# A change to a kernel

A Trainium2 kernel in raw Bass. Each change is traced through the code before it is run; then its result is given, and at the end why.

## The inputs

The reference program's inputs, by name, type and shape:

~~~text
x: float32 [32, 128, 2048]
itok_B_1_7: int32 [32]
itok_B_1_14: int32 [32]
L0_cond_weight: float32 [2048, 2048]
L0_cond_bias: float32 [2048]
L0_cond_lora_a_weights: float32 [8, 16, 2048]
L0_cond_lora_b_weights: float32 [8, 2048, 16]
L0_cond_scaling_factors: float32 [8]
L1_cond_weight: float32 [16, 2048, 2048]
~~~

## The kernel

This version passes the check below. Parts that the changes do not touch are left out, as marked.

~~~python
from contextlib import ExitStack
import concourse.bass as bass
from concourse import mybir
F32 = mybir.dt.float32
F32R = mybir.dt.float32r
I32 = mybir.dt.int32
ALU = mybir.AluOpType
P = 128
NB = 32
T = 16
HT = 8
G = 4
NG = 4
NQ = 8
NA = 8
RANK = 16
NW = 16
C1 = 4
NU = 8
K = 7
LORA_K = (2, 3, 5, 6)
NRAW = 8
NWS = 4
NOST = 4
LB0 = 3
MM = 0.2267
LEAD = 8.0
SAVE_AFTER = 5
def plan_blocks():
    blocks = []
    held = []
    for g in range(NG):
        for k in range(K):
            if k in (2, 5):
                blocks.append(("LA", g, 1 if k == 2 else 3))
            late = []
            for o in range(HT):
                blocks.append(("W", g, k, o))
                if held:
                    blocks += held
                    held = []
                if k == 6:
                    late.append(("LB", g, k, o))
                    if o:
                        blocks.append(late.pop(0))
            if k in (0, 4):
                blocks.append(("LA", g, 0 if k == 0 else 2))
            held += late
        for h in range(2):
            for kc in range(C1):
                for u in range(NU):
                    for j in range(3):
                        blocks.append(("S", g, h, kc, u, j))
                        if held:
                            blocks += held
                            held = []
    return blocks
COST = {"W": 24 * MM, "LA": 16 * MM, "LB": 0.24}
LORA_COST = 0.24
def raws_of(kind, index):
# ... lines 61 to 68 left out
                [("w0", o + HT, 0), ("w0", o, 0)],
                [("scratch", 1, o), ("w0", o, 1)],
                [("w0", o + HT, 0), ("w0", o + HT, 1)]][k]
    if kind == "X":
        g, k, b = index
        b11, b21, b12, b22 = (("x", g, h, b, i) for h in range(2) for i in range(2))
        return [[b11],
# ... lines 76 to 91 left out
def saved(kind, index):
    return (kind == "W" and index[0] == 0 and index[1] in (1, 4, 5, 6)) or (kind == "X" and index[1] == 1)
def pool_steps(kind, index):
    if kind == "W":
        g, k, o = index
        steps = []
        if g == 0:
            steps = {1: ["sub"], 4: ["sub"], 5: ["sub"], 6: ["add"]}.get(k, [])
        if k in (0, 3) or (g == 0 and k in (4, 6)):
            steps = steps + ["eye"]
        return steps
    if kind == "X":
        return {1: ["sub", "add"], 3: ["sub"], 4: ["sub"], 6: ["sub"]}.get(index[1], [])
    if kind == "LA":
        return {2: ["neg"], 3: ["add"]}.get(index[1], [])
    if kind == "S":
        g, h, kc, u, j = index
        return ["eye2"] if u // 2 == kc else []
    return []
def program(nc, xt, a0, w0, w1, bt, bias, row, col, seq, half, scal, eye, out):
    blocks = plan_blocks()
    at = {b: n for n, b in enumerate(blocks)}
    ts, te, now = [], [], 0.0
# ... lines 115 to 120 left out
    slot_of = {b: n for n, b in enumerate(slots)}
    def slot_done(n):
        b = slots[n]
        return at[b[:5] + (2,)] if b[0] == "S" and b[5] == 1 else at[b]
    def half_of(g, k):
        return (g + k) % 2
    def unit_of(g, s):
        return (HT * ((g + 1) % 2) if s < HT else HT * (g % 2)) + s % HT
    def half_done(g, k):
        if k >= 2:
            return at["LA", g, (k - 2) // 2] if k in (2, 6) else at["W", g, k - 2, HT - 1]
        if g == 0:
            return None
        return at["S", g - 1, 1, C1 - 1, 3 if k == 0 else NU - 1, 2]
    def y_done(g, h, u):
        if h == 1:
            return at["S", g, 0, C1 - 1, u, 2]
        return at["W", g, 6 if u >= 4 else 5, HT - 1]
    splits = []
# ... lines 140 to 142 left out
    for g in range(NG):
        for k in range(K):
            n = half_done(g, k)
            need = ts[at["LA", g, 1 if k == 2 else 3] if k in (2, 5) else at["W", g, k, 0]]
            free = te[n] if n is not None else -42.0 + 42.0 * k
            for b in range(G):
                key = free + 0.3 + (need - free) * (b + 0.2) / 4.6
                splits.append((key, need, "X", (g, k, b)))
        for h in range(2):
            for u in range(NU):
# ... lines 153 to 163 left out
                splits.append((need - 16.0 + q, need, "BS", (g, i, q)))
    splits.sort()
    number = {(kind, *index): n for n, (_, _, kind, index) in enumerate(splits)}
    place, prior, landed, raws = [], [], [], {}
    owner = [None] * NRAW
    fills = [0] * NRAW
    saves, save_count = {}, [0] * NRAW
    pool_no, pool_total = {}, 0
    for n, (_, _, kind, index) in enumerate(splits):
        raws[n] = []
        for what in raws_of(kind, index):
# ... lines 175 to 185 left out
        for step, what in enumerate(pool_steps(kind, index)):
# ... lines 187 to 190 left out
        for i, (r, what) in enumerate(raws[n]):
# ... lines 192 to 194 left out
    for g in range(NG):
        for k in range(1, K):
            for o in range(HT):
                for part in range(2 if k in (4, 6) else 1):
                    count += 1
                    ev_no[g, k, o, part] = count
    def out_no(g, h, kc, b):
        return ((g * 2 + h) * C1 + kc) * G + b
    with ExitStack() as ctx:
        def sb(name, shape, dt=F32):
            return ctx.enter_context(nc.sbuf_tensor(name, shape, dt))
        def sem(name):
            return ctx.enter_context(nc.semaphore(name))
        ops = sb("ops", [P, 2 * HT, 2, 512], F32R)
        cb = sb("cb", [P, 4, HT, 512])
        ws = sb("ws", [P, NWS, 2, 1024], F32R)
        raw = sb("raw", [P, NRAW, 1024])
        bs = sb("bs", [P, 2, 2, 1024], F32R)
        lows = sb("lows", [P, G * P], F32R)
        ost = sb("ost", [P, NOST, 512])
        eye_s = sb("eye_s", [P, P])
        bias_s = sb("bias_s", [P, T])
        sorted_f = sb("sorted_f", [P, 3, NB])
        order_i = sb("order_i", [1, 5, NB], I32)
        mask = sb("mask", [P, NB])
        part_s = sb("part_s", [P, NB])
        half_s = sb("half_s", [P, NB])
        scal_s = sb("scal_s", [P, NA])
        first = cb[:, 3].rearrange("p o n -> p (o n)")
        wide = first[0:NB, 0:3 * P].rearrange("p (k n) -> p k n", k=3)
        table = first[0:NB, 384:387]
        row_f, same = first[0:NB, 400:432], first[0:NB, 432:464]
        earlier, key = first[0:NB, 464:496], first[0:NB, 496:528]
        odd, base = first[0:NB, 528:560], first[0:NB, 560:592]
        put, ones = first[0:NB, 592:624], first[0:NB, 624:656]
        key_col, rank = first[0:NB, 656:657], first[0:NB, 658:659]
        odd_i = first[0:NB, 660:692].bitcast(I32)
        row_i, col_i = first[0:NB, 704:736].bitcast(I32), first[0:NB, 736:738].bitcast(I32)
        seq_s = first[0:NB, 768:768 + 4 * NB]
        places, index_row, below, diag = (seq_s[:, NB * i:NB * i + NB] for i in range(4))
        index_col = first[0:NB, 900:901]
        bank = [ctx.enter_context(nc.psum_tensor(f"acc{i}", [P, 512], F32)) for i in range(8)]
        acca = bank[7]
        s_const = sem("s_const")
        s_eye = sem("s_eye")
        s_ids = sem("s_ids")
        s_ones = sem("s_ones")
        s_key = sem("s_key")
        s_count = sem("s_count")
        s_put = sem("s_put")
        s_order = sem("s_order")
        s_mask = sem("s_mask")
        s_raw = [sem(f"s_raw{i}") for i in range(NRAW)]
        s_save = [sem(f"s_save{i}") for i in range(NRAW)]
        s_pool = sem("s_pool")
        s_dadd = sem("s_dadd")
        s_hi = sem("s_hi")
        s_lo = sem("s_lo")
# ... lines 253 to 258 left out
        w0_sums = nc.dram_tensor("w0_sums", (4, HT, P, 1024), F32).ap()
        x_sums = nc.dram_tensor("x_sums", (NG, G, P, 1024), F32).ap()
        sum_of = {1: 0, 4: 1, 5: 2, 6: 3}
        def raw_tile(n, i):
            kind, index = splits[n][2:4]
            t = raw[:, place[raws[n][i][0]], :]
            if kind == "BS":
                return t[0:2 * RANK]
            return t[:, 0:512] if kind == "LA" else t
        def cube(g, h, u):
            return cb[:, 2 * h + u // 4, 2 * u % HT:2 * u % HT + 2, :]
        def bank_of(b):
            if b[0] in ("W", "LB"):
                _, g, k, o = b
                return bank[o % 4] if k == 6 else bank[4 + (HT * k + o) % 3]
            return None
        def l1_bank(h, kc, b):
            return bank[(0 if (h * C1 + kc) % 2 else 4) + b]
        scalar_tasks, vector_tasks, stores = [], [], []
        for n, (key_, _, kind, index) in enumerate(splits):
            scalar_tasks.append((key_, n, "hi", index))
            vector_tasks.append((key_ + 1.2, n, "lo", index))
            if n in dadd_no:
                vector_tasks.append((key_ - 0.5, n, "dadd", index))
        vector_tasks.append((10.0, 0, "mask", None))
        for g in range(NG):
            for i in range(2):
                vector_tasks.append((te[at["LA", g, 2 * i + 1]] + 0.2, 2 * g + i, "low", None))
# ... lines 287 to 300 left out
        scalar_tasks.sort(key=lambda t: t[:2])
        vector_tasks.sort(key=lambda t: t[:2])
        stores.sort()
        def load_order(eng, what, q):
            top = (NB, NW, NA, 2)[what]
            lo, hi = (G * q, G * q + G) if what < 3 else (2 * q + 1, 2 * q + 2)
            _, values = nc.values_load_multi_w_load_instructions(
                order_i[0:1, what, lo:hi], engines=[eng.engine], min_val=0, max_val=top - 1)
            return values
        def load_flags(eng, what, top):
            _, values = nc.values_load_multi_w_load_instructions(
                order_i[0:1, what, 0:T], engines=[eng.engine], min_val=0, max_val=top)
            return values
        block = ctx.enter_context(nc.Block())
        @block.sync
        def _(eng):
            registers = {}
            def order(q, what):
                if (what, q) not in registers:
                    registers.pop((what, q - 4 if what == 0 else q - 2), None)
                    registers[what, q] = load_order(eng, what, q)
                return registers[what, q]
            eng.dma_start(row_i, row).then_inc(s_ids, 16)
            eng.dma_start(col_i, col).then_inc(s_ids, 16)
            eng.dma_start(first[0:NB, 768:768 + 4 * NB + 5], seq).then_inc(s_ids, 16)
            eng.dma_start(eye_s[:], eye).then_inc(s_eye, 16)
            def store(i, where):
                g, h, kc, b = where
                batch = order(2 * g + h, 0)[b]
                eng.wait_ge(s_ev1, i + 1)
                eng.dma_start(out[bass.ds(batch, 1), :, kc * 512:(kc + 1) * 512].rearrange("a p n -> (a p) n"),
                              ost[:, i % NOST, :]).then_inc(s_out[i % NOST], 16)
            def save(n):
                kind, index = splits[n][2:4]
                r, _ = saves[n]
                if n in dadd_no:
                    eng.wait_ge(s_dadd, dadd_no[n])
                else:
                    eng.wait_ge(s_pool, pool_no[n, len(pool_steps(kind, index)) - 1])
                dst = w0_sums[sum_of[index[1]], index[2]] if kind == "W" else x_sums[index[0], index[2]]
                eng.dma_start(dst, raw[:, place[r], :]).then_inc(s_save[place[r]], 16)
            stored, waiting, ordered = 0, [], False
            for r in range(len(place)):
                n, i, what = split_of[r]
                while waiting and raws[waiting[0]][-1][0] + SAVE_AFTER <= r:
                    save(waiting.pop(0))
                if prior[r] is not None:
                    m, j, _ = split_of[prior[r]]
                    while stored < len(stores) and stores[stored][0] <= splits[m][0]:
                        store(*stores[stored][1:])
                        stored += 1
                    kind, index = splits[m][2:4]
                    if j + 1 < len(raws[m]):
                        if m in dadd_no and j == 1:
                            eng.wait_ge(s_dadd, dadd_no[m])
                        else:
                            eng.wait_ge(s_pool, pool_no[m, j])
                    else:
                        eng.wait_ge(s_lo, m + 1)
                        if m in saves:
                            eng.wait_ge(s_save[place[r]], saves[m][1])
                if what[0] not in ("w0", "scratch", "t2") and not ordered:
                    ordered = True
                    eng.wait_ge(s_order, 4)
                dst, done = raw[:, place[r], :], s_raw[place[r]]
                if what[0] == "w0":
                    eng.dma_start(dst, w0[what[1], what[2]]).then_inc(done, 16)
                elif what[0] == "scratch":
                    eng.dma_start(dst, w0_sums[sum_of[what[1]], what[2]]).then_inc(done, 16)
                elif what[0] == "t2":
                    eng.dma_start(dst, x_sums[what[1], what[2]]).then_inc(done, 16)
                elif what[0] == "x":
                    _, g, h, b, ih = what
                    src = xt[bass.ds(order(2 * g + h, 0)[b], 1), ih].rearrange("a p n -> (a p) n")
                    eng.dma_start(dst, src).then_inc(done, 16)
                elif what[0] == "a0":
                    _, g, h, ih = what
                    for b in range(G):
                        src = a0[bass.ds(order(2 * g + h, 2)[b], 1), ih].rearrange("a p n -> (a p) n")
                        eng.dma_start(dst[:, P * b:P * b + P], src).then_inc(done, 16)
                elif what[0] == "bt":
                    _, g, k, q = what
                    h, oh = k // 2, k % 2
                    for b in range(2):
                        src = bt[bass.ds(order(2 * g + h, 2)[2 * q + b], 1), :, oh * 1024:(oh + 1) * 1024]
                        eng.dma_start(dst[RANK * b:RANK * (b + 1)], src.rearrange("a r n -> (a r) n"))\
                            .then_inc(done, 16)
                else:
                    _, g, h, kc, u, j = what
                    q = 2 * g + h
                    src = w1[bass.ds(order(q, 1)[j + (j > 0)], 1), kc, u].rearrange("a p n -> (a p) n")
                    cond = {"cond": order(q, 3)[0], "cond_hint": False} if j == 2 else {}
                    eng.dma_start(dst, src, **cond).then_inc(done, 16)
                if r == 3:
                    eng.dma_start(half_s[:], half).then_inc(s_const, 16)
                    eng.dma_start(scal_s[:], scal).then_inc(s_const, 16)
                    eng.dma_start(bias_s[:], bias).then_inc(s_const, 16)
                if n in saves and i + 1 == len(raws[n]):
                    waiting.append(n)
            for i in range(stored, len(stores)):
                store(*stores[i][1:])
            for k in range(NOST):
                eng.wait_ge(s_out[k], 16 * (NB * C1 // NOST))
        @block.gpsimd
        def _(eng):
            eng.memset(ones, 1.0).then_inc(s_ones, 1)
            eng.wait_ge(s_eye, 16)
            for n, (_, _, kind, index) in enumerate(splits):
                steps = pool_steps(kind, index)
                for i, step in enumerate(steps):
                    if step in ("sub", "add"):
                        for j in range(2):
                            if not (i and j == 0):
                                r = raws[n][i + j][0]
                                eng.wait_ge(s_raw[place[r]], landed[r])
                        if i:
                            eng.wait_ge(s_pool, pool_no[n, i - 1])
                        a, b = raw_tile(n, i), raw_tile(n, i + 1)
                        eng.tensor_tensor(b, b, a, ALU.subtract if step == "sub" else ALU.add).then_inc(s_pool, 1)
                        continue
                    r = raws[n][-1][0]
                    t = raw_tile(n, len(raws[n]) - 1)
                    if i:
                        eng.wait_ge(s_pool, pool_no[n, i - 1])
                    else:
                        eng.wait_ge(s_raw[place[r]], landed[r])
                    if step == "eye":
                        v = t[:, P * index[2]:P * index[2] + P]
                        eng.tensor_tensor(v, v, eye_s[:], ALU.add).then_inc(s_pool, 1)
                    elif step == "neg":
                        eng.tensor_scalar(t, t, -1.0, None, ALU.mult).then_inc(s_pool, 1)
                    else:
                        c = 2 * index[3] % 4
                        for s2 in range(2):
                            v = t[:, 512 * s2 + P * (c + s2):512 * s2 + P * (c + s2) + P]
                            ins = eng.tensor_tensor(v, v, eye_s[:], ALU.add)
                        ins.then_inc(s_pool, 1)
        def a_view(n):
            return ws[:, n % NWS, 0, :].rearrange("p (t n) -> p t n", t=HT)
        def split_views(n):
# ... lines 441 to 447 left out
                k = unit_of(g, 2 * u)
                v, hi, lo = cube(g, h, u), ops[:, k:k + 2, 0, :], ops[:, k:k + 2, 1, :]
                return [(v, hi)], [(v, hi, lo)]
            t = raw_tile(n, len(raws[n]) - 1)
            if kind == "X":
                g, k, b = index
                i = HT * half_of(g, k)
# ... lines 455 to 465 left out
        def _(eng):
            for _, n, what, index in scalar_tasks:
                if what == "ev1":
                    g, h, kc, b = index
                    if n >= NOST:
                        eng.wait_ge(s_out[n % NOST], 16 * (n // NOST))
                    eng.wait_ge(s_mm, at["S", g, h, kc, NU - 1, max(0, b - 1)] + 1)
                    eng.copy(ost[:, n % NOST, :], l1_bank(h, kc, b)[:]).then_inc(s_ev1, 1)
                    continue
                if what == "ev0":
                    g, k, o, _ = index
                    if g:
                        eng.wait_ge(s_lo, number["Y", g - 1, 0, o // 2] + 1)
                    else:
                        eng.wait_ge(s_order, 4)
                    eng.wait_ge(s_mm, at["W", g, k, o] + 1)
                    eng.copy(cb[:, 0, o, :], bank_of(("W", g, k, o))[:]).then_inc(s_v, 1)
                    continue
                kind = splits[n][2]
                if n in dadd_no:
                    eng.wait_ge(s_dadd, dadd_no[n])
                elif pool_steps(kind, index):
                    eng.wait_ge(s_pool, pool_no[n, len(pool_steps(kind, index)) - 1])
                elif raws[n]:
                    r = raws[n][-1][0]
                    eng.wait_ge(s_raw[place[r]], landed[r])
                if kind in ("W", "LA", "S"):
                    m = slot_of[(kind,) + index]
                    if m >= NWS:
                        eng.wait_ge(s_mm, slot_done(m - NWS) + 1)
                elif kind == "X":
                    m = half_done(*index[:2])
                    if m is not None:
                        eng.wait_ge(s_mm, m + 1)
                elif kind == "Y":
                    g, h, u = index
                    eng.wait_ge(s_mm, y_done(g, h, u) + 1)
                    final = ((g, 2, 2 * u + 1, 0), (g, 4, 2 * u - HT + 1, 1),
                             (g, 6, 2 * u + 1, 0), (g, 6, 2 * u - HT + 1, 1))[2 * h + u // 4]
                    eng.wait_ge(s_ev0, ev_no[final])
                elif kind == "BS":
                    g, i, q = index
                    if i >= 2:
                        eng.wait_ge(s_mm, at["W", g, LORA_K[i - 2], HT - 1] + 1)
                    elif g:
                        eng.wait_ge(s_mm, at["LB" if i else "W", g - 1, LORA_K[i + 2], HT - 1] + 1)
                for src, hi in split_views(n)[0]:
                    ins = eng.copy(hi, src)
                ins.then_inc(s_hi, 1)
        @block.vector
        def _(eng):
            eng.wait_ge(s_ids, 48)
            eng.tensor_copy(row_f, row_i).then_inc(s_key, 1)
            eng.tensor_copy(table[:, 1:3], col_i).then_inc(s_key, 1)
            eng.tensor_copy(table[:, 0:1], index_col).then_inc(s_key, 1)
            eng.wait_ge(s_key, 3)
            eng.tensor_scalar(same, row_f, table[:, 1:2], None, ALU.is_equal).then_inc(s_key, 1)
            eng.scalar_tensor_tensor(out=base, in0=row_f, scalar=float(NB), in1=index_row,
                                     op0=ALU.mult, op1=ALU.add).then_inc(s_key, 1)
            eng.tensor_copy(wide, table.unsqueeze(2).to_broadcast([NB, 3, P])).then_inc(s_key, 1)
            eng.wait_ge(s_key, 4)
            eng.tensor_tensor(earlier, same, below, ALU.mult).then_inc(s_key, 1)
            eng.wait_ge(s_count, 1)
            counted = acca[0:NB, 0:2 * NB]
            eng.tensor_copy(odd_i, counted[:, NB:2 * NB]).then_inc(s_key, 1)
            eng.wait_ge(s_key, 8)
            eng.tensor_scalar(odd_i, odd_i, 1, None, ALU.bitwise_and).then_inc(s_key, 1)
            eng.tensor_copy(key, counted[:, NB:2 * NB]).then_inc(s_key, 1)
            eng.wait_ge(s_key, 10)
            eng.tensor_tensor(key, key, odd_i, ALU.subtract).then_inc(s_key, 1)
            eng.wait_ge(s_key, 11)
            eng.tensor_tensor(key, counted[:, 0:NB], key, ALU.subtract).then_inc(s_key, 1)
            eng.wait_ge(s_key, 12)
            eng.tensor_scalar(key, key, 1.5, -2048.0, ALU.is_gt, ALU.mult).then_inc(s_key, 1)
            eng.wait_ge(s_key, 13)
            eng.tensor_tensor(key, key, base, ALU.add).then_inc(s_key, 1)
            eng.wait_ge(s_key, 14)
            eng.tensor_tensor(odd, key, diag, ALU.mult).then_inc(s_key, 1)
            eng.wait_ge(s_key, 15)
            eng.tensor_reduce(key_col, odd, mybir.AxisListType.X, ALU.add).then_inc(s_key, 1)
            eng.wait_ge(s_key, 16)
            eng.tensor_scalar(same, key, key_col[:, 0:1], None, ALU.is_lt).then_inc(s_key, 1)
            eng.wait_ge(s_key, 17)
            eng.tensor_reduce(rank, same, mybir.AxisListType.X, ALU.add).then_inc(s_key, 1)
            eng.wait_ge(s_key, 18)
            eng.tensor_scalar(put, places, rank[:, 0:1], None, ALU.is_equal).then_inc(s_key, 1)
            eng.wait_ge(s_put, 1)
            eng.tensor_copy(sorted_f[:].rearrange("p k b -> p (k b)"), acca[:, 0:3 * NB]).then_inc(s_order, 1)
            eng.wait_ge(s_order, 1)
            eng.tensor_copy(order_i[:, 0:3, :], sorted_f[0:1]).then_inc(s_order, 1)
            pairs = sorted_f[0:1, 1, :].rearrange("p (q two) -> p q two", two=2)
            eng.tensor_tensor(order_i[:, 3, 0:T], pairs[:, :, 0], pairs[:, :, 1], ALU.not_equal)\
                .then_inc(s_order, 1)
            eng.wait_ge(s_order, 3)
            eng.tensor_scalar(order_i[:, 4, 0:T], order_i[:, 3, 0:T], -3.0, 3.0, ALU.mult, ALU.add)\
                .then_inc(s_order, 1)
            idsb_f = sorted_f[:, 2, :]
            for _, n, what, index in vector_tasks:
                if what == "mask":
                    eng.wait_ge(s_const, 48)
                    eng.tensor_scalar(mask[:], idsb_f, 0.0, scal_s[:, 0:1], ALU.is_equal, ALU.mult)\
                        .then_inc(s_mask, 1)
                    for a in range(1, NA):
                        eng.tensor_scalar(part_s[:], idsb_f, float(a), scal_s[:, a:a + 1], ALU.is_equal,
                                          ALU.mult).then_inc(s_mask, 1)
                        eng.wait_ge(s_mask, 2 * a)
                        eng.tensor_tensor(mask[:], mask[:], part_s[:], ALU.add).then_inc(s_mask, 1)
                        eng.wait_ge(s_mask, 2 * a + 1)
                    eng.tensor_tensor(mask[:], mask[:], half_s[:], ALU.mult).then_inc(s_mask, 1)
                    eng.wait_ge(s_mask, 2 * NA)
                    continue
                if what == "dadd":
                    eng.wait_ge(s_pool, pool_no[n, 0])
                    r = raws[n][2][0]
                    eng.wait_ge(s_raw[place[r]], landed[r])
                    a, b = raw_tile(n, 1), raw_tile(n, 2)
                    eng.tensor_tensor(b, b, a, ALU.add).then_inc(s_dadd, 1)
# ... lines 583 to 605 left out
                if what == "ev0":
# ... lines 607 to 640 left out
                    else:
                        ins = eng.scalar_tensor_tensor(out=c22, in0=acc, scalar=hi_bias, in1=c22,
                                                       op0=ALU.add, op1=ALU.add)
                    ins.then_inc(s_ev0, 1)
                    continue
                eng.wait_ge(s_hi, n + 1)
                for src, hi, lo in split_views(n)[1]:
                    ins = eng.tensor_tensor(lo, src, hi, ALU.subtract) if hi is not None else eng.tensor_copy(lo, src)
                ins.then_inc(s_lo, 1)
        @block.tensor
        def _(eng):
            eng.wait_ge(s_ones, 1)
            eng.wait_ge(s_key, 7)
            eng.matmul(acca[0:NB, 0:NB], ones, same, start=True, stop=True)
            eng.matmul(acca[0:NB, NB:2 * NB], ones, earlier, start=True, stop=True).then_inc(s_count, 1)
            eng.wait_ge(s_key, 19)
            for k in range(3):
                ins = eng.matmul(acca[:, NB * k:NB * (k + 1)], wide[:, k, :], put, start=True, stop=True)
            ins.then_inc(s_put, 1)
            eng.wait_ge(s_order, 4)
            differ, turned = load_flags(eng, 3, 1), load_flags(eng, 4, 3)
            for blk in blocks:
                if blk[0] == "LA":
                    _, g, i = blk
                    k = (0, 2, 4, 5)[i]
                    n, h = slot_of[blk], HT * half_of(g, k)
                    eng.wait_ge(s_lo, number[blk] + 1)
                    if i % 2:
                        eng.wait_ge(s_lo, max(number["X", g, k, b] for b in range(G)) + 1)
                    elif i == 0 and g:
                        eng.wait_ge(s_ev1, out_no(g - 1, 1, 2, 3) + 1)
                    elif i == 2:
                        eng.wait_ge(s_low, 4 * g + 2)
                    for t in range(HT):
                        for w in range(2):
                            ins = eng.matmul(acca[:], a_view(n)[:, t, :], ops[:, h + t, w, :],
                                             start=(i % 2 == 0 and t == 0 and w == 0),
                                             stop=(i % 2 == 1 and t == HT - 1 and w == 1))
                    ins.then_inc(s_mm, 1)
                elif blk[0] == "W":
                    _, g, k, o = blk
                    n, h, acc = slot_of[blk] % NWS, HT * half_of(g, k), bank_of(blk)[:]
                    if o == 0 and k not in (2, 5):
                        eng.wait_ge(s_lo, max(number["X", g, k, b] for b in range(G)) + 1)
                    eng.wait_ge(s_lo, number[blk] + 1)
                    if k == 6:
                        if o >= 4:
# ... lines 688 to 699 left out
                    for t in range(HT):
                        wh, wl = ws[:, n, 0, P * t:P * t + P], ws[:, n, 1, P * t:P * t + P]
                        xh, xl = ops[:, h + t, 0, :], ops[:, h + t, 1, :]
                        eng.matmul(acc, wh, xh, start=(t == 0), stop=False)
                        eng.matmul(acc, wh, xl, start=False, stop=False)
                        if t == HT - 1 and k in (2, 3, 5):
                            i = LORA_K.index(k)
                            if o == 0:
                                eng.wait_ge(s_lo, max(number["BS", g, i, q] for q in range(2)) + 1)
                                eng.wait_ge(s_low, 4 * g + 2 * (i // 2) + 2)
                            for q in range(2):
# ... lines 711 to 713 left out
                        ins = eng.matmul(acc, wl, xh, start=False, stop=(t == HT - 1))
                    ins.then_inc(s_mm, 1)
                elif blk[0] == "LB":
                    _, g, k, o = blk
                    acc = bank_of(blk)[:]
                    if o == 0:
                        eng.wait_ge(s_lo, max(number["BS", g, 3, q] for q in range(2)) + 1)
                    eng.wait_ge(s_ev0, ev_no[g, 6, o, 0])
                    for q in range(2):
# ... lines 723 to 726 left out
                else:
# ... lines 728 to 743 left out
                    for s2 in range(2):
# ... lines 745 to 752 left out
                        for b in ((0, 1), (2,), (3,))[j]:
# ... lines 754 to 758 left out
                            ins = eng.matmul(acc, yl, wh, start=False, stop=end)
                    ins.then_inc(s_mm, 1)
def kernel(x, itok_B_1_7, itok_B_1_14, L0_cond_weight, L0_cond_bias, L0_cond_lora_a_weights,
           L0_cond_lora_b_weights, L0_cond_scaling_factors, L1_cond_weight):
# ... lines 763 to 765 left out
    c = np.ascontiguousarray
    x = np.asarray(x)
    at = np.arange(NB)
    quad, lane = at // G, at % G
    places = np.where(lane < 2, 2 * quad + lane, NB // 2 + 2 * quad + lane - 2)
    arrays = {
        "xt": c(x.reshape(NB, P, 2, HT, P).transpose(0, 2, 4, 3, 1)).reshape(NB, 2, P, HT * P),
# ... lines 773 to 776 left out
        .reshape(NW, C1, NU, P, 1024),
        "bt": c(np.asarray(L0_cond_lora_b_weights).transpose(0, 2, 1)),
        "bias": c(np.asarray(L0_cond_bias).reshape(T, P).T),
        "row": c(np.broadcast_to(np.asarray(itok_B_1_14).reshape(1, NB), (NB, NB))),
        "col": c(np.stack([np.asarray(itok_B_1_14), np.asarray(itok_B_1_7)], axis=1)),
        "seq": c(np.hstack([np.tile(places, (NB, 1)), np.tile(at, (NB, 1)), at[:, None] < at[None, :],
                            np.eye(NB), np.tile(at[:, None], (1, 5))]).astype(np.float32)),
        "half": c((np.arange(P)[:, None] % 32 // RANK == np.arange(NB)[None, :] % 2).astype(np.float32)),
        "scal": c(np.broadcast_to(np.asarray(L0_cond_scaling_factors).reshape(1, NA), (P, NA))),
        "eye": np.eye(P, dtype=np.float32),
    }
    nc = bacc.Bacc("TRN2", target_bir_lowering=False, num_devices=1, dynamic_dma_scratch_size=1024)
    aps = {name: nc.dram_tensor(name, a.shape, mybir.dt.from_np(a.dtype), kind="ExternalInput").ap()
           for name, a in arrays.items()}
    o = nc.dram_tensor("out", (NB, P, T * P), F32, kind="ExternalOutput").ap()
# ... lines 792 to 795 left out
~~~

## The check

Each version is built for the chip and then run in the instruction-level simulator with its race detector on. The run must end, and the outputs must be finite and agree with the reference within bounds. A version can fail by a data race, a semaphore race, a deadlock, NaN or inf, wrong values, a read of memory that it has not written, or a refusal by the build. The simulator fills memory that was never written with NaN and refuses most reads of bytes that still belong to an earlier tile. The race detector takes semaphore waits and drains, with what follows from them, as order. Queue order serves between TensorE's matmuls and transposes, except in the row-tile case below; on another engine it does not order a compute instruction's write after an earlier compute instruction's read, whatever the distance. It also counts as data races, when nothing orders them, two engines on one PSUM bank and 32-partition quadrant, reads included; two matmuls from different row tiles of one tiling mode into one bank and quadrant; and two Pool instructions in which different Q7 cores both read or both write the same 16 partitions, the cores being counted from each operand's start partition. A wait on an engine's compute instruction covers its earlier compute instructions. Most reads of SBUF or PSUM bytes last written under another tensor's name are refused, padding included.

## Change 1, to the kernel above

~~~diff
--- before.py
+++ after.py
@@ -23,6 +23,9 @@
 NWS = 4
 NOST = 4
 LB0 = 3
+IDS = 5 * NB + 3
+STEP = 2048.0
+WARM = 11
 MM = 0.2267
 LEAD = 8.0
 SAVE_AFTER = 5
@@ -69,6 +72,8 @@
                 [("w0", o + HT, 0), ("w0", o, 0)],
                 [("scratch", 1, o), ("w0", o, 1)],
                 [("w0", o + HT, 0), ("w0", o + HT, 1)]][k]
+    if kind == "XH":
+        return [("x", 0, 0, index[1], 0)] if index[0] == 0 else []
     if kind == "X":
         g, k, b = index
         b11, b21, b12, b22 = (("x", g, h, b, i) for h in range(2) for i in range(2))
@@ -108,7 +113,7 @@
         g, h, kc, u, j = index
         return ["eye2"] if u // 2 == kc else []
     return []
-def program(nc, xt, a0, w0, w1, bt, bias, row, col, seq, half, scal, eye, out):
+def program(nc, xt, a0, w0, w1, bt, bias, ids, half, scal, eye, out):
     blocks = plan_blocks()
     at = {b: n for n, b in enumerate(blocks)}
     ts, te, now = [], [], 0.0
@@ -146,6 +151,9 @@
             need = ts[at["LA", g, 1 if k == 2 else 3] if k in (2, 5) else at["W", g, k, 0]]
             free = te[n] if n is not None else -42.0 + 42.0 * k
             for b in range(G):
+                if g == k == 0:
+                    splits += [(-42.0 + b, need, "XH", (0, b)), (-38.0 + b, need, "XH", (1, b))]
+                    continue
                 key = free + 0.3 + (need - free) * (b + 0.2) / 4.6
                 splits.append((key, need, "X", (g, k, b)))
         for h in range(2):
@@ -164,6 +172,10 @@
                 splits.append((need - 16.0 + q, need, "BS", (g, i, q)))
     splits.sort()
     number = {(kind, *index): n for n, (_, _, kind, index) in enumerate(splits)}
+    def x_split(g, k, part=1):
+        if g == k == 0:
+            return max(number["XH", part, b] for b in range(G))
+        return max(number["X", g, k, b] for b in range(G))
     place, prior, landed, raws = [], [], [], {}
     owner = [None] * NRAW
     fills = [0] * NRAW
@@ -214,25 +226,25 @@
         ost = sb("ost", [P, NOST, 512])
         eye_s = sb("eye_s", [P, P])
         bias_s = sb("bias_s", [P, T])
-        sorted_f = sb("sorted_f", [P, 3, NB])
+        sorted_f = sb("sorted_f", [P, NB])
         order_i = sb("order_i", [1, 5, NB], I32)
         mask = sb("mask", [P, NB])
         part_s = sb("part_s", [P, NB])
         half_s = sb("half_s", [P, NB])
         scal_s = sb("scal_s", [P, NA])
         first = cb[:, 3].rearrange("p o n -> p (o n)")
-        wide = first[0:NB, 0:3 * P].rearrange("p (k n) -> p k n", k=3)
-        table = first[0:NB, 384:387]
-        row_f, same = first[0:NB, 400:432], first[0:NB, 432:464]
-        earlier, key = first[0:NB, 464:496], first[0:NB, 496:528]
-        odd, base = first[0:NB, 528:560], first[0:NB, 560:592]
-        put, ones = first[0:NB, 592:624], first[0:NB, 624:656]
-        key_col, rank = first[0:NB, 656:657], first[0:NB, 658:659]
-        odd_i = first[0:NB, 660:692].bitcast(I32)
-        row_i, col_i = first[0:NB, 704:736].bitcast(I32), first[0:NB, 736:738].bitcast(I32)
-        seq_s = first[0:NB, 768:768 + 4 * NB]
-        places, index_row, below, diag = (seq_s[:, NB * i:NB * i + NB] for i in range(4))
-        index_col = first[0:NB, 900:901]
+        wide = first[0:NB, 0:P]
+        ids_i = first[0:NB, 128:128 + IDS].bitcast(I32)
+        ids_f = first[0:NB, 384:384 + IDS]
+        row_f, index_row = ids_f[:, 0:NB + 1], ids_f[:, NB + 1:2 * NB + 2]
+        index_col, id14_col = ids_f[:, 2 * NB + 1:2 * NB + 2], ids_f[:, NB:NB + 1]
+        id7_col = ids_f[:, 2 * NB + 2:2 * NB + 3]
+        sides = ids_f[:, 2 * NB + 3:4 * NB + 3].rearrange("p (s n) -> p s n", s=2)
+        places = ids_f[:, 4 * NB + 3:5 * NB + 3]
+        near = first[0:NB, 640:704].rearrange("p (s n) -> p s n", s=2)
+        base, pair, key = (first[0:NB, c:c + NB + 1] for c in (704, 740, 776))
+        below, put, ones = (first[0:NB, c:c + NB] for c in (812, 844, 876))
+        rank, odd_i = first[0:NB, 908:909], first[0:NB, 912:912 + NB + 1].bitcast(I32)
         bank = [ctx.enter_context(nc.psum_tensor(f"acc{i}", [P, 512], F32)) for i in range(8)]
         acca = bank[7]
         s_const = sem("s_const")
@@ -244,6 +256,7 @@
         s_put = sem("s_put")
         s_order = sem("s_order")
         s_mask = sem("s_mask")
+        s_first = [sem(f"s_first{b}") for b in range(G)]
         s_raw = [sem(f"s_raw{i}") for i in range(NRAW)]
         s_save = [sem(f"s_save{i}") for i in range(NRAW)]
         s_pool = sem("s_pool")
@@ -280,7 +293,7 @@
             vector_tasks.append((key_ + 1.2, n, "lo", index))
             if n in dadd_no:
                 vector_tasks.append((key_ - 0.5, n, "dadd", index))
-        vector_tasks.append((10.0, 0, "mask", None))
+        vector_tasks.append((20.0, 0, "mask", None))
         for g in range(NG):
             for i in range(2):
                 vector_tasks.append((te[at["LA", g, 2 * i + 1]] + 0.2, 2 * g + i, "low", None))
@@ -301,9 +314,9 @@
         scalar_tasks.sort(key=lambda t: t[:2])
         vector_tasks.sort(key=lambda t: t[:2])
         stores.sort()
-        def load_order(eng, what, q):
+        def load_order(eng, what, q, first=0, last=G):
             top = (NB, NW, NA, 2)[what]
-            lo, hi = (G * q, G * q + G) if what < 3 else (2 * q + 1, 2 * q + 2)
+            lo, hi = (G * q + first, G * q + last) if what < 3 else (2 * q + 1, 2 * q + 2)
             _, values = nc.values_load_multi_w_load_instructions(
                 order_i[0:1, what, lo:hi], engines=[eng.engine], min_val=0, max_val=top - 1)
             return values
@@ -320,9 +333,7 @@
                     registers.pop((what, q - 4 if what == 0 else q - 2), None)
                     registers[what, q] = load_order(eng, what, q)
                 return registers[what, q]
-            eng.dma_start(row_i, row).then_inc(s_ids, 16)
-            eng.dma_start(col_i, col).then_inc(s_ids, 16)
-            eng.dma_start(first[0:NB, 768:768 + 4 * NB + 5], seq).then_inc(s_ids, 16)
+            eng.dma_start(ids_i, ids).then_inc(s_ids, 16)
             eng.dma_start(eye_s[:], eye).then_inc(s_eye, 16)
             def store(i, where):
                 g, h, kc, b = where
@@ -339,7 +350,7 @@
                     eng.wait_ge(s_pool, pool_no[n, len(pool_steps(kind, index)) - 1])
                 dst = w0_sums[sum_of[index[1]], index[2]] if kind == "W" else x_sums[index[0], index[2]]
                 eng.dma_start(dst, raw[:, place[r], :]).then_inc(s_save[place[r]], 16)
-            stored, waiting, ordered = 0, [], False
+            stored, waiting, ordered, batches = 0, [], False, []
             for r in range(len(place)):
                 n, i, what = split_of[r]
                 while waiting and raws[waiting[0]][-1][0] + SAVE_AFTER <= r:
@@ -350,6 +361,8 @@
                         store(*stores[stored][1:])
                         stored += 1
                     kind, index = splits[m][2:4]
+                    if kind == "XH":
+                        m = number["XH", 1, index[1]]
                     if j + 1 < len(raws[m]):
                         if m in dadd_no and j == 1:
                             eng.wait_ge(s_dadd, dadd_no[m])
@@ -361,7 +374,7 @@
                             eng.wait_ge(s_save[place[r]], saves[m][1])
                 if what[0] not in ("w0", "scratch", "t2") and not ordered:
                     ordered = True
-                    eng.wait_ge(s_order, 4)
+                    eng.wait_ge(s_order, 1)
                 dst, done = raw[:, place[r], :], s_raw[place[r]]
                 if what[0] == "w0":
                     eng.dma_start(dst, w0[what[1], what[2]]).then_inc(done, 16)
@@ -369,6 +382,17 @@
                     eng.dma_start(dst, w0_sums[sum_of[what[1]], what[2]]).then_inc(done, 16)
                 elif what[0] == "t2":
                     eng.dma_start(dst, x_sums[what[1], what[2]]).then_inc(done, 16)
+                elif what[0] == "x" and splits[n][2] == "XH":
+                    b = what[3]
+                    batches.append(load_order(eng, 0, 0, b, b + 1)[0])
+                    src = xt[bass.ds(batches[b], 1), 0].rearrange("a p n -> (a p) n")
+                    eng.dma_start(dst[:, 0:512], src[:, 0:512]).then_inc(done, 16)
+                    if b == G - 1:
+                        for c in range(G):
+                            src = xt[bass.ds(batches[c], 1), 0].rearrange("a p n -> (a p) n")
+                            late = raw[:, place[raws[number["XH", 0, c]][0][0]], 512:1024]
+                            eng.dma_start(late, src[:, 512:1024]).then_inc(s_first[c], 16)
+                        registers[0, 0] = batches
                 elif what[0] == "x":
                     _, g, h, b, ih = what
                     src = xt[bass.ds(order(2 * g + h, 0)[b], 1), ih].rearrange("a p n -> (a p) n")
@@ -391,7 +415,7 @@
                     src = w1[bass.ds(order(q, 1)[j + (j > 0)], 1), kc, u].rearrange("a p n -> (a p) n")
                     cond = {"cond": order(q, 3)[0], "cond_hint": False} if j == 2 else {}
                     eng.dma_start(dst, src, **cond).then_inc(done, 16)
-                if r == 3:
+                if r == 14:
                     eng.dma_start(half_s[:], half).then_inc(s_const, 16)
                     eng.dma_start(scal_s[:], scal).then_inc(s_const, 16)
                     eng.dma_start(bias_s[:], bias).then_inc(s_const, 16)
@@ -448,6 +472,13 @@
                 k = unit_of(g, 2 * u)
                 v, hi, lo = cube(g, h, u), ops[:, k:k + 2, 0, :], ops[:, k:k + 2, 1, :]
                 return [(v, hi)], [(v, hi, lo)]
+            if kind == "XH":
+                part, b = index
+                t = raw_tile(number["XH", 0, b], 0)[:, 512 * part:512 * part + 512]
+                i = 4 * part
+                v = t.rearrange("p (t n) -> p t n", t=4)
+                hi, lo = (ops[:, i:i + 4, w, P * b:P * b + P] for w in range(2))
+                return [(v, hi)], [(v, hi, lo)]
             t = raw_tile(n, len(raws[n]) - 1)
             if kind == "X":
                 g, k, b = index
@@ -476,8 +507,6 @@
                     g, k, o, _ = index
                     if g:
                         eng.wait_ge(s_lo, number["Y", g - 1, 0, o // 2] + 1)
-                    else:
-                        eng.wait_ge(s_order, 4)
                     eng.wait_ge(s_mm, at["W", g, k, o] + 1)
                     eng.copy(cb[:, 0, o, :], bank_of(("W", g, k, o))[:]).then_inc(s_v, 1)
                     continue
@@ -489,6 +518,8 @@
                 elif raws[n]:
                     r = raws[n][-1][0]
                     eng.wait_ge(s_raw[place[r]], landed[r])
+                elif kind == "XH":
+                    eng.wait_ge(s_first[index[1]], 16)
                 if kind in ("W", "LA", "S"):
                     m = slot_of[(kind,) + index]
                     if m >= NWS:
@@ -514,52 +545,45 @@
                 ins.then_inc(s_hi, 1)
         @block.vector
         def _(eng):
-            eng.wait_ge(s_ids, 48)
-            eng.tensor_copy(row_f, row_i).then_inc(s_key, 1)
-            eng.tensor_copy(table[:, 1:3], col_i).then_inc(s_key, 1)
-            eng.tensor_copy(table[:, 0:1], index_col).then_inc(s_key, 1)
-            eng.wait_ge(s_key, 3)
-            eng.tensor_scalar(same, row_f, table[:, 1:2], None, ALU.is_equal).then_inc(s_key, 1)
+            eng.wait_ge(s_ids, 16)
+            eng.tensor_copy(ids_f, ids_i).then_inc(s_key, 1)
+            eng.wait_ge(s_key, 1)
+            eng.scalar_tensor_tensor(out=near, in0=row_f[:, 0:NB].unsqueeze(1).to_broadcast([NB, 2, NB]),
+                                     scalar=id14_col, in1=sides, op0=ALU.is_equal, op1=ALU.mult).then_inc(s_key, 1)
             eng.scalar_tensor_tensor(out=base, in0=row_f, scalar=float(NB), in1=index_row,
                                      op0=ALU.mult, op1=ALU.add).then_inc(s_key, 1)
-            eng.tensor_copy(wide, table.unsqueeze(2).to_broadcast([NB, 3, P])).then_inc(s_key, 1)
+            eng.wait_ge(s_count, 1)
+            before, after = (acca[0:NB, c:c + NB + 1] for c in (0, NB + 1))
+            eng.tensor_copy(odd_i, before).then_inc(s_key, 1)
             eng.wait_ge(s_key, 4)
-            eng.tensor_tensor(earlier, same, below, ALU.mult).then_inc(s_key, 1)
-            eng.wait_ge(s_count, 1)
-            counted = acca[0:NB, 0:2 * NB]
-            eng.tensor_copy(odd_i, counted[:, NB:2 * NB]).then_inc(s_key, 1)
+            eng.tensor_scalar(odd_i, odd_i, 1, None, ALU.bitwise_and).then_inc(s_key, 1)
+            eng.wait_ge(s_key, 5)
+            eng.scalar_tensor_tensor(out=pair, in0=odd_i, scalar=STEP, in1=after,
+                                     op0=ALU.mult, op1=ALU.add).then_inc(s_key, 1)
+            eng.wait_ge(s_key, 6)
+            eng.scalar_tensor_tensor(out=key, in0=pair, scalar=STEP, in1=base,
+                                     op0=ALU.min, op1=ALU.subtract).then_inc(s_key, 1)
+            eng.wait_ge(s_key, 7)
+            eng.tensor_scalar(below, key[:, 0:NB], key[:, NB:NB + 1], None, ALU.is_gt).then_inc(s_key, 1)
             eng.wait_ge(s_key, 8)
-            eng.tensor_scalar(odd_i, odd_i, 1, None, ALU.bitwise_and).then_inc(s_key, 1)
-            eng.tensor_copy(key, counted[:, NB:2 * NB]).then_inc(s_key, 1)
-            eng.wait_ge(s_key, 10)
-            eng.tensor_tensor(key, key, odd_i, ALU.subtract).then_inc(s_key, 1)
-            eng.wait_ge(s_key, 11)
-            eng.tensor_tensor(key, counted[:, 0:NB], key, ALU.subtract).then_inc(s_key, 1)
-            eng.wait_ge(s_key, 12)
-            eng.tensor_scalar(key, key, 1.5, -2048.0, ALU.is_gt, ALU.mult).then_inc(s_key, 1)
-            eng.wait_ge(s_key, 13)
-            eng.tensor_tensor(key, key, base, ALU.add).then_inc(s_key, 1)
-            eng.wait_ge(s_key, 14)
-            eng.tensor_tensor(odd, key, diag, ALU.mult).then_inc(s_key, 1)
-            eng.wait_ge(s_key, 15)
-            eng.tensor_reduce(key_col, odd, mybir.AxisListType.X, ALU.add).then_inc(s_key, 1)
-            eng.wait_ge(s_key, 16)
-            eng.tensor_scalar(same, key, key_col[:, 0:1], None, ALU.is_lt).then_inc(s_key, 1)
-            eng.wait_ge(s_key, 17)
-            eng.tensor_reduce(rank, same, mybir.AxisListType.X, ALU.add).then_inc(s_key, 1)
-            eng.wait_ge(s_key, 18)
+            eng.tensor_reduce(rank, below, mybir.AxisListType.X, ALU.add).then_inc(s_key, 1)
+            eng.wait_ge(s_key, 9)
             eng.tensor_scalar(put, places, rank[:, 0:1], None, ALU.is_equal).then_inc(s_key, 1)
+            eng.tensor_copy(wide, id7_col.to_broadcast([NB, P])).then_inc(s_key, 1)
             eng.wait_ge(s_put, 1)
-            eng.tensor_copy(sorted_f[:].rearrange("p k b -> p (k b)"), acca[:, 0:3 * NB]).then_inc(s_order, 1)
-            eng.wait_ge(s_order, 1)
-            eng.tensor_copy(order_i[:, 0:3, :], sorted_f[0:1]).then_inc(s_order, 1)
-            pairs = sorted_f[0:1, 1, :].rearrange("p (q two) -> p q two", two=2)
+            eng.tensor_copy(order_i[:, 0:2, :].rearrange("p k b -> p (k b)"), acca[0:1, 128:128 + 2 * NB])\
+                .then_inc(s_order, 1)
+            eng.wait_ge(s_put, 2)
+            eng.tensor_copy(sorted_f[:], acca[:, 192:192 + NB]).then_inc(s_order, 1)
+            eng.wait_ge(s_order, 2)
+            eng.tensor_copy(order_i[:, 2, :], sorted_f[0:1]).then_inc(s_order, 1)
+            pairs = order_i[:, 1, :].rearrange("p (q two) -> p q two", two=2)
             eng.tensor_tensor(order_i[:, 3, 0:T], pairs[:, :, 0], pairs[:, :, 1], ALU.not_equal)\
                 .then_inc(s_order, 1)
-            eng.wait_ge(s_order, 3)
+            eng.wait_ge(s_order, 4)
             eng.tensor_scalar(order_i[:, 4, 0:T], order_i[:, 3, 0:T], -3.0, 3.0, ALU.mult, ALU.add)\
                 .then_inc(s_order, 1)
-            idsb_f = sorted_f[:, 2, :]
+            idsb_f = sorted_f[:]
             for _, n, what, index in vector_tasks:
                 if what == "mask":
                     eng.wait_ge(s_const, 48)
@@ -650,14 +674,21 @@
         @block.tensor
         def _(eng):
             eng.wait_ge(s_ones, 1)
-            eng.wait_ge(s_key, 7)
-            eng.matmul(acca[0:NB, 0:NB], ones, same, start=True, stop=True)
-            eng.matmul(acca[0:NB, NB:2 * NB], ones, earlier, start=True, stop=True).then_inc(s_count, 1)
-            eng.wait_ge(s_key, 19)
-            for k in range(3):
-                ins = eng.matmul(acca[:, NB * k:NB * (k + 1)], wide[:, k, :], put, start=True, stop=True)
-            ins.then_inc(s_put, 1)
-            eng.wait_ge(s_order, 4)
+            eng.wait_ge(s_key, 2)
+            for side in range(2):
+                c = (NB + 1) * side
+                eng.matmul(acca[0:NB, c:c + NB], ones, near[:, side, :], start=True, stop=True)
+                ins = eng.matmul(acca[0:NB, c + NB:c + NB + 1], near[:, side, :], ones[:, 0:1], start=True, stop=True)
+            ins.then_inc(s_count, 1)
+            eng.wait_ge(s_key, 10)
+            eng.matmul(acca[0:1, 128:128 + NB], index_col, put, start=True, stop=True)
+            eng.matmul(acca[0:1, 128 + NB:128 + 2 * NB], id14_col, put, start=True, stop=True).then_inc(s_put, 1)
+            eng.wait_ge(s_key, 11)
+            eng.matmul(acca[:, 192:192 + NB], wide, put, start=True, stop=True).then_inc(s_put, 1)
+            eng.wait_ge(s_hi, 1)
+            for i in range(WARM):
+                eng.matmul(bank[0][:], ws[:, 0, 0, 0:P], ws[:, 0, 0, 0:512], start=True, stop=True)
+            eng.wait_ge(s_order, 5)
             differ, turned = load_flags(eng, 3, 1), load_flags(eng, 4, 3)
             for blk in blocks:
                 if blk[0] == "LA":
@@ -666,7 +697,7 @@
                     n, h = slot_of[blk], HT * half_of(g, k)
                     eng.wait_ge(s_lo, number[blk] + 1)
                     if i % 2:
-                        eng.wait_ge(s_lo, max(number["X", g, k, b] for b in range(G)) + 1)
+                        eng.wait_ge(s_lo, x_split(g, k) + 1)
                     elif i == 0 and g:
                         eng.wait_ge(s_ev1, out_no(g - 1, 1, 2, 3) + 1)
                     elif i == 2:
@@ -681,7 +712,7 @@
                     _, g, k, o = blk
                     n, h, acc = slot_of[blk] % NWS, HT * half_of(g, k), bank_of(blk)[:]
                     if o == 0 and k not in (2, 5):
-                        eng.wait_ge(s_lo, max(number["X", g, k, b] for b in range(G)) + 1)
+                        eng.wait_ge(s_lo, x_split(g, k, 0) + 1)
                     eng.wait_ge(s_lo, number[blk] + 1)
                     if k == 6:
                         if o >= 4:
@@ -700,6 +731,8 @@
                     for t in range(HT):
                         wh, wl = ws[:, n, 0, P * t:P * t + P], ws[:, n, 1, P * t:P * t + P]
                         xh, xl = ops[:, h + t, 0, :], ops[:, h + t, 1, :]
+                        if g == k == o == 0 and t == 4:
+                            eng.wait_ge(s_lo, x_split(g, k) + 1)
                         eng.matmul(acc, wh, xh, start=(t == 0), stop=False)
                         eng.matmul(acc, wh, xl, start=False, stop=False)
                         if t == HT - 1 and k in (2, 3, 5):
@@ -766,7 +799,7 @@
     c = np.ascontiguousarray
     x = np.asarray(x)
     at = np.arange(NB)
-    quad, lane = at // G, at % G
+    quad, lane, id14 = at // G, at % G, np.asarray(itok_B_1_14)
     places = np.where(lane < 2, 2 * quad + lane, NB // 2 + 2 * quad + lane - 2)
     arrays = {
         "xt": c(x.reshape(NB, P, 2, HT, P).transpose(0, 2, 4, 3, 1)).reshape(NB, 2, P, HT * P),
@@ -777,10 +810,9 @@
         .reshape(NW, C1, NU, P, 1024),
         "bt": c(np.asarray(L0_cond_lora_b_weights).transpose(0, 2, 1)),
         "bias": c(np.asarray(L0_cond_bias).reshape(T, P).T),
-        "row": c(np.broadcast_to(np.asarray(itok_B_1_14).reshape(1, NB), (NB, NB))),
-        "col": c(np.stack([np.asarray(itok_B_1_14), np.asarray(itok_B_1_7)], axis=1)),
-        "seq": c(np.hstack([np.tile(places, (NB, 1)), np.tile(at, (NB, 1)), at[:, None] < at[None, :],
-                            np.eye(NB), np.tile(at[:, None], (1, 5))]).astype(np.float32)),
+        "ids": c(np.hstack([np.tile(id14, (NB, 1)), id14[:, None], np.tile(at, (NB, 1)), at[:, None],
+                            np.asarray(itok_B_1_7)[:, None], at[:, None] < at, STEP * (at[:, None] > at),
+                            np.tile(places, (NB, 1))]).astype(np.int32)),
         "half": c((np.arange(P)[:, None] % 32 // RANK == np.arange(NB)[None, :] % 2).astype(np.float32)),
         "scal": c(np.broadcast_to(np.asarray(L0_cond_scaling_factors).reshape(1, NA), (P, NA))),
         "eye": np.eye(P, dtype=np.float32),
~~~

### Trace

1. The hunks, in order.
- Constants `IDS` = 163, `STEP`, `WARM`.
- `raws_of`: kind `XH`, one raw for part 0, none for part 1.
- `program`: `ids` replaces `row, col, seq`.
- `splits`: for g = k = 0, eight `XH` splits, keys -42..-39 and -38..-35.
- `x_split`: last split number of an x half.
- `sorted_f` shrinks to [P, 32]; new views in `cb[:, 3]`.
- Semaphores `s_first[0..3]`.
- `mask` task key 10 to 20.
- `load_order`: sub-range.
- Sync: one `ids` DMA on `s_ids`; `batches`; reuse wait remapped to `XH` part 1; `s_order` wait 4 to 1; half-tile x loads; constants at r == 14.
- `split_views`: `XH` into `ops[:, 0:4]` or `ops[:, 4:8]`.
- Scalar: `s_order` wait in `ev0` removed; `s_first` wait added.
- Vector and tensor preambles rewritten on bank 7 with `s_key`, `s_count`, `s_put`, `s_order`; warm matmuls into bank 0.
- `x_split` in LA and W; a wait at t == 4.
- Host: array `ids`.

2. Layout. Host columns: 32+1+32+1+1+32+32+32 = 163 = `IDS`. In `first`: `wide` 0:128, `ids_i` 128:291, `ids_f` 384:547, `near` 640:704, `base` 704:737, `pair` 740:773, `key` 776:809, `below` 812:844, `put` 844:876, `ones` 876:908, `rank` 908, `odd_i` 912:945. The ranges are disjoint. `id14_col` is column 32, `index_col` 65, `id7_col` 66, `sides` 67:131, `places` 131:163, as the host stacks them. SBUF use shrinks.

3. `s_key` counts on VectorE: `ids_f` 1, `near` 2, `base` 3, `odd_i` copy 4, and-mask 5, `pair` 6, `key` 7, `below` 8, `rank` 9, `put` 10, `wide` 11. One DMA raises `s_ids`, matching `wait_ge(s_ids, 16)`. Each reader waits for its producer's count, and `base` (3) falls under `wait_ge(s_key, 6)`. TensorE waits 2 for `near`, 10 for `put`, 11 for `wide`; all three counts match.

4. First use of bank 7. Four matmuls write columns 0:32, 32, 33:65, 65 on partitions 0:32; the last raises `s_count`, and the Trainium skill, "TensorE: Matmul & The Clock Gate", states that matmuls end in program order. VectorE reads `before` and `after` behind `wait_ge(s_count, 1)`, at counts 4 and 6. The next TensorE write stands behind `wait_ge(s_key, 10)`, which covers both reads. Each of these reads has a single PSUM input, and every matmul has `start=True, stop=True`, so nothing accumulates.

5. Does the sort keep its meaning? `near[p, 0, n]` is 1 for p < n with equal id; `ones` times it gives the earlier count of n in column n, and `near` as stationary gives the same count on partition n in column 32. Side 1 gives 2048 times the later count. `min(pair, 2048)` is 2048 when the earlier count is odd or a later twin exists. The old test, total - (earlier - odd) > 1.5, held in the same two cases. The new `key` is the negative of the old one and `is_gt` replaces `is_lt`, so `rank` is unchanged.

6. Second use of bank 7. TensorE:
`eng.matmul(acca[0:1, 128 + NB:128 + 2 * NB], id14_col, put, ...).then_inc(s_put, 1)` makes `s_put` 1;
`eng.wait_ge(s_key, 11)`;
`eng.matmul(acca[:, 192:192 + NB], wide, put, ...).then_inc(s_put, 1)` makes it 2.
VectorE: the `wide` copy makes `s_key` 11; `eng.wait_ge(s_put, 1)`; the copy from `acca[0:1, 128:128 + 2 * NB]` into `order_i`; only after that `eng.wait_ge(s_put, 2)`.
The copy reads bank 7, quadrant 0, columns 128:192. The third matmul writes bank 7, all four quadrants, columns 192:224. Is either ordered before the other? The matmul waits for count 11, raised by the instruction before the copy, so it does not wait for the copy; TensorE's next wait on VectorE, `wait_ge(s_order, 5)`, stands after the matmul. The copy waits for `s_put` 1, which can be met before the matmul starts. No wait joins them in either direction. The Trainium skill, "PSUM — Partial Sum Buffer", states that two engines on one bank and quadrant collide even at different columns, and the check counts this as a data race. In the old code one increment after all three matmuls guarded the only read. This pair is unordered on every schedule.

7. `s_order` now runs to 5: rows 0:2 at 1, `sorted_f` 2, row 2 at 3, row 3 at 4, row 4 at 5. `wait_ge(s_order, 2)` covers rows 1 and `sorted_f`, `wait_ge(s_order, 4)` row 3, and TensorE's wait for 5 precedes `load_flags`. Sync waits only for 1, enough for rows 0 and 1. Rows 2 and 3 (`a0`, `bt`, `w1` loads) are covered once sync has passed any `wait_ge(s_lo, m + 1)`, since `lo` tasks follow the preamble on VectorE. Whether the first `a0` load lies after such a wait is set by split keys that are left out.

8. The removed `ev0` wait. The copy into `cb[:, 0, o, :]` waits on `s_mm`, and every block matmul follows `wait_ge(s_order, 5)`; the order survives through that chain.

9. `XH` loads. For b = 0..3 columns 0:512 land on `s_raw`; at b = 3 columns 512:1024 of the four slots land on `s_first[c]`, 16 each. Scalar waits `s_raw` for part 0 and `s_first[b]` for part 1. On slot reuse m becomes the part 1 split, `raws[m]` is empty, `j + 1 < 0` fails, and `wait_ge(s_lo, m + 1)` covers both halves. `half_of(0, 0)` is 0, so block ("W", 0, 0, 0) reads `ops` 0..3 behind `x_split(0, 0, 0)` and 4..7 behind the wait at t == 4. Later W blocks and LA follow that wait on the same queue. How `landed` is counted is left out.

10. Warm matmuls. They read `ws[:, 0, 0, 0:512]` behind `wait_ge(s_hi, 1)`, which is a written range if split 0 fills slot 0; the W keys are left out. Bank 0 is next written at k = 6 with `start=(t == 0)`. In TensorE's program they come after the matmul of step 6.

11. Constants at r == 14. `mask` waits `s_const` 48 at key 20; sync needs the reuse waits of the early raws to reach r = 14, and their keys are not printed, so no cycle can be shown.

12. Weighing. The certain fault is the one in step 6: the VectorE read of `acca[0:1, 128:192]` against the TensorE write of `acca[:, 192:224]`, bank 7, quadrant 0, in the preamble before any block runs. The open points of steps 7, 10 and 11 rest on unprinted lines and are met no earlier in the programs. The printed operands show no broken hardware rule. The forecast is a data race, reported as a PSUM bank conflict.

Verdict before the run: it fails with a data race (chance of passing: 4 in 100).

### Result

The version failed with a data race.

~~~text
PsumBankConflict: PSUM bank conflict (core 0): DVE READ(acc7) and the earlier PE WRITE(acc7) both use PSUM bank 7, partitions 0-31, and nothing orders them: the earlier instruction is PE instruction #7 and engine DVE is only synchronized with PE instructions through #6.
Prior Instruction I-18489 :  PE Matmult wait:S[s_key]>=11 out=[dt.float32@acc7_set+192:[[512, 128], [1, 32]]] in=[dt.float32@cb_set+13132:[[16384, 32], [1, 32]], dt.float32@cb_set+12288:[[16384, 32], [1, 128]]] start_tensor_calc=True stop_tensor_calc=True tile_size=(32, 128) tile_position=(0, 0)  update:S[s_put]++1
Current Instruction I-14966 : DVE TensorCopy wait:S[s_put]>=1 out=[dt.int32@order_i_set:[[160, 1], [1, 64]]] in=[dt.float32@acc7_set+128:[[512, 1], [1, 64]]]  update:S[s_order]++1
~~~

## Trying a fix

Step 6 found it: PE #7, behind `s_key` 11, writes bank 7 while the DVE copy into `order_i` waits only for `s_put` 1, which PE #6 supplies. The repair needs separate banks; bank 6 is idle here, and raising the wait would give up the early release of rows 0 and 1.

~~~diff
--- before.py
+++ after.py
@@ -575,5 +575,5 @@
                 .then_inc(s_order, 1)
             eng.wait_ge(s_put, 2)
-            eng.tensor_copy(sorted_f[:], acca[:, 192:192 + NB]).then_inc(s_order, 1)
+            eng.tensor_copy(sorted_f[:], bank[6][:, 0:NB]).then_inc(s_order, 1)
             eng.wait_ge(s_order, 2)
             eng.tensor_copy(order_i[:, 2, :], sorted_f[0:1]).then_inc(s_order, 1)
@@ -685,5 +685,5 @@
             eng.matmul(acca[0:1, 128 + NB:128 + 2 * NB], id14_col, put, start=True, stop=True).then_inc(s_put, 1)
             eng.wait_ge(s_key, 11)
-            eng.matmul(acca[:, 192:192 + NB], wide, put, start=True, stop=True).then_inc(s_put, 1)
+            eng.matmul(bank[6][:, 0:NB], wide, put, start=True, stop=True).then_inc(s_put, 1)
             eng.wait_ge(s_hi, 1)
             for i in range(WARM):
~~~

The copy into `order_i` then reads bank 7 alone, and `sorted_f` reads bank 6 behind `s_put` 2. Block matmuls reuse either bank only after `s_order` 5, which covers both reads. No count or space changes. What remains is what the first fault may hide: the range read by the warm matmuls behind `s_hi` 1, the first `a0` load behind `s_order` 1, and the constants at r == 14, all resting on left-out keys. Chance of passing: 80 in 100.

The patched version passed the check.

The run confirms that the version with separate banks passes; it was not run on a chip. The patch cures the fault and gives up nothing that the change set out to do. "The repair needs separate banks" is too strong: a wait for `s_put` 2 before the first copy would order the pair too. Both edits were run together; that other wait was not run.

## Why change 1 failed

The deciding rule is in the check and in the Trainium skill, "PSUM — Partial Sum Buffer": two engines on one bank and quadrant collide even at different columns, so disjoint column ranges protect nothing. In the passing kernel the only `s_put` increment came with the last of the three matmuls, ahead of the only read. A chip would be harmed too when the two overlap in time, by that page a `PSUM_COLLISION` error and wrong reads (not run).

The trace in hindsight. Step 6 decided it and named the same two instructions as the message. Steps 7, 9, 10 and 11 left points open on left-out lines: the first `a0` load behind `wait_ge(s_order, 1)`, the count in `landed`, whether the warm matmuls read a written part of `ws`, and a cycle through `s_const` at r == 14. The patched version keeps all of those lines, and the check reported none of them there. The trace named no second fault.

To carry over. When one semaphore increment after a group of matmuls is split so that another engine can read PSUM earlier, check every remaining matmul of the group against that read by bank and 32-partition quadrant, not by column range. Any two accesses from different engines that share both, reads included, need an order between them in either direction, or another bank or quadrant.
